# A change to a kernel

A Trainium2 kernel in Tile for eight cores. Each change is traced through the code before it is run; then its result is given, and at the end why.

## The kernel

This version passes the check below. Parts that the changes do not touch are left out, as marked.

~~~python
from contextlib import ExitStack
import numpy as np
import concourse.bass as bass
from concourse import mybir
from concourse.libnrt import PhysicalAddress, get_dma_mask_from_physical, logical_to_physical_core_id
from concourse.masks import make_identity
ALL8 = ("core_a", "core_b", "hbm")
BF = mybir.dt.bfloat16
F32 = mybir.dt.float32
ALU = mybir.AluOpType
ACT = mybir.ActivationFunctionType
AX = mybir.AxisListType
NB = 2
T = 2048
S = 128
H = 1024
QK_W = 1152
F_W = 1288
SCALE = 192 ** (-0.5)
def input_shard_spec():
    return {
        "x": (ALL8, None, None),
# ... lines 23 to 38 left out
def kernel(tc, ins, outs):
# ... lines 40 to 42 left out
    V, A, G, PE = nc.vector, nc.scalar, nc.gpsimd, nc.tensor
    groups = [list(range(8))]
    with ExitStack() as es:
        cst = es.enter_context(tc.sbuf_pool(name="cst", bufs=1))
        frt = es.enter_context(tc.sbuf_pool(name="frt", bufs=1))
        wrk = es.enter_context(tc.sbuf_pool(name="wrk", bufs=2))
        ps = es.enter_context(tc.psum_pool(name="ps", bufs=1))
        pre_es, mid_es = ExitStack(), ExitStack()
        mid = mid_es.enter_context(tc.sbuf_pool(name="mid", bufs=1))
        pre = pre_es.enter_context(tc.sbuf_pool(name="pre", bufs=1, side="right"))
        EG = mybir.EngineType
        es.enter_context(tc.manual_schedule(engines={EG.PE, EG.DVE, EG.Activation, EG.Pool, EG.SP}))
        def bank(i, shape, dtype=F32):
            return ps.tile(shape, dtype, tag=f"k{i}", bufs=1, name=f"k{i}")
        ident = cst.tile([128, 128], BF, name="ident")
        wrm = frt.tile([128, 512], BF, name="wrm")
        V.memset(wrm[:], 0.0)
        cwn = pre.tile([128, 64, 7], BF, name="cwn")
        nc.sync.dma_start(out=cwn[:], in_=ins["L0_tok_conv_in_w"][:, :, :])
        xps, gps = {}, {}
        xp = pre.tile([128, 2056], BF, name="xp")
        V.memset(xp[0:64, 0:3], 0.0)
        V.memset(xp[64:128, 0:2], 0.0)
        V.memset(xp[0:64, 3 + T : 2056], 0.0)
        V.memset(xp[64:128, 2 + T : 2056], 0.0)
        gp = mid.tile([128, 2052], BF, name="gp")
        V.memset(gp[:, 0:2], 0.0)
        V.memset(gp[:, 2050:2052], 0.0)
        for b in range(NB):
            xps[b], gps[b] = xp, gp
        def load_x(b, e0, e1):
            e0.dma_start(out=xp[0:64, 3 : 3 + T], in_=x[b])
            e1.dma_start(out=xp[64:128, 2 : 2 + T], in_=x[b])
        load_x(0, nc.sync, nc.scalar)
        make_identity(nc, ident[:])
        act_warm = cst.tile([128, 1], F32, name="act_warm")
        A.activation(out=act_warm[:], in_=wrm[:, 0:1], func=ACT.Gelu)
        def fill(n, k, w=512):
            t = bank(k, [128, 512])
            for _ in range(n):
                PE.matmul(t[:, 0:w], lhsT=wrm[:, 0:128], rhs=wrm[:, 0:w], start=True, stop=True)
        fill(10, 7, 256)
        prmb = cst.tile([128, 16], BF, name="prmb")
        prm = cst.tile([128, 4], F32, name="prm")
        prg = cst.tile([128, 4], F32, name="prg")
        prd = cst.tile([128, 5], F32, name="prd")
        pww = pre.tile([128, 128], BF, name="pww")
        wqb = pre.tile([128, 3, 768], BF, name="wqb")
        nc.sync.dma_start(out=wqb[:], in_=ins["L0_attn_w_qb"][:, :].rearrange("(c p) n -> p c n", p=128))
        nc.scalar.dma_start(out=pww[:], in_=ins["L0_tok_pw_w"][:, :, 0])
        nc.scalar.dma_start(out=prmb[:, 8:13], in_=ins["L0_tok_dw_w"][:, 0, :])
        wkv = pre.tile([128, 1024], BF, name="wkv")
        nc.sync.dma_start(out=wkv[:], in_=ins["L0_attn_w_kvb"][:, :])
        for i, k in enumerate(["L0_tok_gn1_w", "L0_tok_gn1_b"]):
            nc.scalar.dma_start(out=prmb[:, i : i + 1], in_=ins[k][:].unsqueeze(1))
        nc.scalar.dma_start(out=prmb[:, 13:14], in_=ins["L0_tok_dw_b"][:].unsqueeze(1))
        wo = mid.tile([128, 4, 1024], BF, name="wo")
        nc.sync.dma_start(out=wo[:], in_=ins["L0_attn_w_o"][:, :].rearrange("(h d) o -> d h o", d=128))
        nc.sync.dma_start(out=prmb[:, 7:8], in_=ins["L0_attn_g_kva"][:].unsqueeze(1))
        waq = frt.tile([128, 8, 384], BF, name="waq")
        nc.sync.dma_start(out=waq[:].rearrange("p (j c) n -> p j c n", j=2),
            in_=ins["L0_attn_w_qa"][:, :].rearrange("(j p c) n -> p j c n", j=2, p=128))
        wak = frt.tile([128, 8, 192], BF, name="wak")
        nc.sync.dma_start(out=wak[:].rearrange("p (j c) n -> p j c n", j=2),
            in_=ins["L0_attn_w_kva"][:, :].rearrange("(j p c) n -> p j c n", j=2, p=128))
        tab = cst.tile([128, 384], F32, name="tab")
        nc.sync.dma_start(out=tab[:], in_=nc.inline_tensor(_tables(), name="ropetab")[:, :])
        for i, k in enumerate(["L0_tok_gn2_w", "L0_tok_gn2_b"]):
            nc.sync.dma_start(out=prmb[:, 2 + i : 3 + i], in_=ins[k][:].unsqueeze(1))
        nc.sync.dma_start(out=prmb[:, 4:7], in_=ins["L0_attn_g_qa"][:].rearrange("(c p) -> p c", p=128))
        ones = cst.tile([128, 128], F32, name="ones")
        V.memset(ones[:], 1.0 / 128.0)
        pw_m = cst.tile([128, 8], F32, name="pw_m")
        G.memset(pw_m[:, 0:1], -0.5)
        G.memset(pw_m[:, 1:3], 0.5)
        G.memset(pw_m[:, 5:6], 0.0)
        G.memset(pw_m[:, 6:7], 1e-5)
        G.tensor_copy(out=prd[:], in_=prmb[:, 8:13])
        hs = [cst.tile([128, H], F32, name=f"h{b}") for b in range(NB)]
        qk_mine = [cst.tile([128, QK_W], BF, name=f"qkm{j}") for j in range(2)]
        vo_mine = [cst.tile([128, 2, 1024], BF, name=f"vom{j}") for j in range(2)]
        f_mine = cst.tile([128, F_W], BF, name="fm")
        qk_all = [cst.tile([128, 8, QK_W], BF, name=f"qka{j}") for j in range(2)]
        vo_all = [cst.tile([128, 8, 2, 1024], BF, name=f"voa{j}") for j in range(2)]
        f_all = cst.tile([128, 8, F_W], BF, name="fa")
        cce = ExitStack()
        cc = cce.enter_context(
            tc.collective(replica_groups=groups, shared_outs=[a[:] for a in (qk_all + vo_all + [f_all])], sems=5)
        )
        def send(i, dst, src, pat="R p f -> S p R f"):
            inc = cc.remote_dma_broadcast_einops(dst, src, remote_sem=cc.sems[i], repeat=pat)
            cc.wait_inc(cc.sems[i], inc, acquire=[dst])
        def send_qk(j):
            send(j, qk_all[j][:], qk_mine[j][:])
        def send_vo(j):
            send(2 + j, vo_all[j][:].rearrange("p r a o -> p r (a o)"), vo_mine[j][:].rearrange("p a o -> p (a o)"))
        wts = {}
        def wt_tr(h, k):
            t = bank(k, [128, 5, 128], BF)
            for c in range(3):
                PE.transpose(t[:, c, :], wqb[:, c, 192 * h : 192 * h + 128], ident[:])
            PE.transpose(t[:, 3, :], wkv[:, 256 * h : 256 * h + 128], ident[:])
            PE.transpose(t[:, 4, :], wkv[:, 256 * h + 128 : 256 * h + 256], ident[:])
            wts[h] = ((mid if h == 3 else pre).tile([128, 5, 128], BF, name=f"wt{h}"), t)
        def wt_ev(h, eng):
            wt, t = wts[h]
            (A.copy if eng is A else V.tensor_copy)(out=wt[:], in_=t[:])
        def rope_cols(h):
            j, hh = h // 2, h % 2
            G.tensor_copy(
                out=qk_mine[j][:, 768:1152].rearrange("p (c a q) -> p c a q", c=3, a=2)[:, :, hh, :],
                in_=wqb[:, :, 192 * h + 128 : 192 * h + 192],
            )
        def wqk_mm(h, k):
            wt = wts[h][0]
            t = bank(k, [128, 3, 128])
            for c in range(3):
                PE.matmul(t[:, c, :], lhsT=wt[:, c, :], rhs=wt[:, 3, :], start=True, stop=True)
            wts["m", h] = t
        def wqk_ev(h, eng):
            j, hh = h // 2, h % 2
            (A.copy if eng is A else V.tensor_copy)(
                out=qk_mine[j][:, 384 * hh : 384 * hh + 384].rearrange("p (c q) -> p c q", c=3), in_=wts["m", h][:]
            )
        def vo_mm(h, q, k):
            t = bank(k, [128, 512])
            PE.matmul(t[:], lhsT=wts[h][0][:, 4, :], rhs=wo[:, h, 512 * q : 512 * q + 512], start=True, stop=True)
            wts["v", h, q] = t
        def vo_ev(h, q, eng):
            j, hh = h // 2, h % 2
            dst, t = vo_mine[j][:, hh, 512 * q : 512 * q + 512], wts["v", h, q]
            if eng is A:
                A.activation(out=dst, in_=t[:], func=ACT.Copy, scale=gqa[:, 3:4])
            else:
                V.tensor_scalar(out=dst, in0=t[:], scalar1=gqa[:, 3:4], scalar2=None, op0=ALU.mult)
# ... lines 178 to 191 left out
        def f_tr8(k):
            t = bank(k, [128, 8, 128], BF)
            for c in range(8):
                PE.transpose(t[:, c, :], wb[:, c, :], ident[:])
            A.copy(out=f_mine[:, 0:1024].rearrange("d (p c) -> d c p", c=8), in_=t[:])
        cw = pre.tile([128, 4, 128], BF, name="cw")
        pwk = mid.tile([128, 5, 128], BF, name="pwk")
        pwt = pre.tile([128, 128], BF, name="pwt")
        b2 = cst.tile([128, 1], F32, name="b2")
        gqa = prg[:, 0:4]
        cvs, gst, gsc, s2s = {}, {}, {}, {}
        def conv_mm(b, j, k):
            if j == 0:
                gst[b] = wrk.tile([128, 4, 6], F32, name="gn_st")
            c = bank(k, [128, 512])
            for p in range(4):
                PE.matmul(
                    c[:], lhsT=cw[:, p, :], rhs=xps[b][:, 2 * p + 512 * j : 2 * p + 512 * j + 512], start=p == 0, stop=p == 3
                )
            cvs[b, j] = c
        def conv_st(b, j):
            V.bn_stats(out=gst[b][:, j, :], in_=cvs[b, j][:])
        def pw_mm(b, j, k):
            if j == 0:
                gst[b, 2] = wrk.tile([128, 2, 6], F32, name="gn_st2")
            c = bank(k, [128, 512])
            for t in range(5):
                a0 = t + 1024 * j
                PE.matmul(c[:], lhsT=pwk[:, t, :], rhs=gps[b][:, a0 : a0 + 1023 : 2], start=t == 0, stop=t == 4)
            cvs[b, 4 + j] = c
        def pw_st(b, j):
            V.bn_stats(out=gst[b, 2][:, j, :], in_=cvs[b, 4 + j][:])
        def gn_a(b, st, nch, extra):
            s2 = wrk.tile([128, 2], F32, name="gn_s2")
            V.bn_aggr(out=s2[:], in_=st[:, 0:nch, :].rearrange("p a b -> p (a b)"))
            if extra:
                V.tensor_add(out=s2[:, 0:1], in0=s2[:, 0:1], in1=b2[:])
            V.scalar_tensor_tensor(
                out=s2[:, 1:2], in0=s2[:, 0:1], scalar=s2[:, 0:1], in1=s2[:, 1:2], op0=ALU.mult, op1=ALU.add
            )
            s2s[b] = s2
        def gn_b(b, k, gi, extra, mid=None):
            pm = bank(k, [128, 2])
            PE.matmul(pm[:], lhsT=ones[:], rhs=s2s[b][:], start=True, stop=True)
            m = wrk.tile([128, 2], F32, name="gn_m")
            v = wrk.tile([128, 5], F32, name="gn_v")
# ... lines 238 to 263 left out
            gsc[b] = (v[:, 2:3], v[:, 3:4])
        def gelu1(b, j):
            sc, bi = gsc[b]
            A.activation(out=gps[b][:, 2 + 512 * j : 2 + 512 * j + 512], in_=cvs[b, j][:], func=ACT.Gelu, bias=bi, scale=sc)
        def gelu2(b, j):
            sc, bi = gsc[b]
            A.activation(out=hs[b][:, 512 * j : 512 * j + 512], in_=cvs[b, 4 + j][:], func=ACT.Gelu, bias=bi, scale=sc)
        lns = {}
        def ln_stat(key, src, j):
            if j == 0:
                lns[key] = wrk.tile([128, 2, 6], F32, name="ln_st")
            V.bn_stats(out=lns[key][:, j, :], in_=src[:, 512 * j : 512 * j + 512])
        def ln_r(key):
            mv = wrk.tile([128, 3], F32, name="ln_mv")
            V.bn_aggr(out=mv[:, 0:2], in_=lns[key][:].rearrange("p a b -> p (a b)"))
            V.tensor_scalar(out=mv[:, 1:2], in0=mv[:, 1:2], scalar1=1e-5, scalar2=None, op0=ALU.add)
            G.tensor_tensor(out=mv[:, 2:3], in0=mv[:, 1:2], in1=pw_m[:, 0:1], op=ALU.pow)
            xn = wrk.tile([128, H], BF, name="xn", bufs=1)
            xt = wrk.tile([128, 8, 128], BF, name="xt")
            lns[key] = (mv, xn, xt)
        def ln_n(key, src, j):
            mv, xn, xt = lns[key]
            V.tensor_scalar(
                out=xn[:, 512 * j : 512 * j + 512],
                in0=src[:, 512 * j : 512 * j + 512],
                scalar1=mv[:, 0:1],
                scalar2=mv[:, 2:3],
                op0=ALU.subtract,
                op1=ALU.mult,
            )
        def ln_t(key, q, k, eng):
            mv, xn, xt = lns[key]
            t = bank(k, [128, 4, 128], BF)
            for c in range(4):
                i = 4 * q + c
                src = xn[:, 512 * q + c : 512 * q + c + 509 : 4] if key[0] == "a" else xn[:, 128 * i : 128 * i + 128]
                PE.transpose(t[:, c, :], src, ident[:])
            (A.copy if eng is A else V.tensor_copy)(out=xt[:, 4 * q : 4 * q + 4, :], in_=t[:])
        def ln_t8(key, k):
            mv, xn, xt = lns[key]
            t = bank(k, [128, 8, 128], BF)
            for i in range(8):
                q, c = i // 4, i % 4
                src = xn[:, 512 * q + c : 512 * q + c + 509 : 4] if key[0] == "a" else xn[:, 128 * i : 128 * i + 128]
                PE.transpose(t[:, i, :], src, ident[:])
            A.copy(out=xt[:], in_=t[:])
        qkv = {}
        def qa_mm(b, k0, k1, c0, c1):
            if c0 == 0:
                qkv[b] = (bank(k0, [128, 384]), bank(k1, [128, 192]))
            qa, kv = qkv[b]
            xt = lns["a", b][2]
            for c in range(c0, c1):
                PE.matmul(qa[:], lhsT=xt[:, c, :], rhs=waq[:, c, :], start=c == 0, stop=c == 7)
                PE.matmul(kv[:], lhsT=xt[:, c, :], rhs=wak[:, c, :], start=c == 0, stop=c == 7)
        def kv_mm1(b, k):
            kv = bank(k, [128, 192])
            xt = lns["a", b][2]
            for c in range(8):
                PE.matmul(kv[:], lhsT=xt[:, c, :], rhs=wak[:, c, :], start=c == 0, stop=c == 7)
            kvs = wrk.tile([128, 192], F32, name="kvs", bufs=1)
            A.copy(out=kvs[:], in_=kv[:])
            qkv["kvs"] = kvs
        def qa_mm1(b, k):
            qa = bank(k, [128, 384])
            xt = lns["a", b][2]
            for c in range(8):
                PE.matmul(qa[:], lhsT=xt[:, c, :], rhs=waq[:, c, :], start=c == 0, stop=c == 7)
            qkv[b] = (qa, qkv["kvs"])
        def qa_rms(b):
            qa, kv = qkv[b]
            ss = wrk.tile([128, 2], F32, name="ss")
            dump = wrk.tile([128, 384], BF, name="dump", bufs=1)
            A.activation(out=dump[:], in_=qa[:], func=ACT.Square, scale=384.0 ** (-0.5), accum_out=ss[:, 0:1])
            A.activation(out=dump[:, 0:128], in_=kv[:, 0:128], func=ACT.Square, scale=128.0 ** (-0.5), accum_out=ss[:, 1:2])
            qkv["ss", b] = ss
        def qa_rms2(b):
            qa, kv = qkv[b]
            ss = qkv["ss", b]
            r = wrk.tile([128, 2], F32, name="rr")
            G.tensor_tensor(out=r[:], in0=ss[:], in1=pw_m[:, 1:3], op=ALU.pow)
            if b == 0:
                qa_kk(kv)
            qa_r(b, r, qa, kv)
        def qa_kk(kv):
            kt = wrk.tile([128, 128], F32, name="kt", bufs=1)
            V.tensor_tensor(out=kt[:, 0:64], in0=kv[:, 128:192], in1=tab[:, 0:64], op=ALU.mult)
            V.tensor_tensor(out=kt[:, 64:96], in0=kv[:, 160:192], in1=tab[:, 64:96], op=ALU.mult)
            V.tensor_tensor(out=kt[:, 96:128], in0=kv[:, 128:160], in1=tab[:, 96:128], op=ALU.mult)
            kk = wrk.tile([128, 128], BF, name="kk", bufs=1)
            V.tensor_tensor(out=kk[:, 0:64], in0=kt[:, 0:64], in1=kt[:, 64:128], op=ALU.add)
            G.tensor_copy(out=kk[:, 64:96], in_=kk[:, 32:64])
            G.tensor_scalar(out=kk[:, 96:128], in0=kk[:, 0:32], scalar1=-1.0, scalar2=None, op0=ALU.mult)
            qkv["kk"] = kk
        def qa_r(b, r, qa, kv):
            V.tensor_scalar(out=r[:], in0=r[:], scalar1=1e-6, scalar2=None, op0=ALU.add)
            V.reciprocal(out=r[:], in_=r[:])
            qcn = wrk.tile([128, 384], BF, name="qcn", bufs=1)
            V.tensor_scalar(out=qcn[:], in0=qa[:], scalar1=r[:, 0:1], scalar2=None, op0=ALU.mult)
            kc = cst.tile([128, 128], BF, name=f"kc{b}")
            qkv["kc", b] = (kc, kv, r)
            qkv[b] = (qcn, kc, qkv["kk"])
        def qa_kc(b):
            kc, kv, r = qkv["kc", b]
            A.activation(out=kc[:], in_=kv[:, 0:128], func=ACT.Copy, scale=r[:, 1:2])
        states = {}
        def qa_tr(b, k):
            qcn, kc, kk = qkv[b]
            t = bank(k, [128, 5, 128], BF)
            for c in range(3):
                PE.transpose(t[:, c, :], qcn[:, 128 * c : 128 * c + 128], ident[:])
            PE.transpose(t[:, 3, :], kc[:], ident[:])
            PE.transpose(t[:, 4, :], kk[:], ident[:])
            qct = cst.tile([128, 3, 128], BF, name=f"qct{b}")
            for c in range(3):
                V.tensor_scalar(out=qct[:, c, :], in0=t[:, c, :], scalar1=gqa[:, c : c + 1], scalar2=None, op0=ALU.mult)
            kct = cst.tile([128, 128], BF, name=f"kct{b}")
            A.activation(out=kct[:], in_=t[:, 3, :], func=ACT.Copy, scale=gqa[:, 3:4])
            kkt = cst.tile([128, 128], BF, name=f"kkt{b}")
            A.copy(out=kkt[:], in_=t[:, 4, :])
            states[b] = (qct, kc, kct, kkt)
# ... lines 385 to 390 left out
        V.tensor_copy(out=cw[:, 0:3, :], in_=t[:, 0:3, :])
        V.tensor_copy(out=cw[0:64, 3, :], in_=t[0:64, 3, :])
# ... lines 393 to 397 left out
        PE.transpose(tp[:], pww[:], ident[:])
        A.copy(out=pwt[:], in_=tp[:])
        conv_mm(0, 2, 4)
        conv_st(0, 2)
        conv_mm(0, 3, 5)
        conv_st(0, 3)
        load_x(1, nc.sync, nc.sync)
        wt_tr(0, 0)
        wt_ev(0, A)
        wt_tr(1, 1)
        wt_ev(1, A)
        tb = bank(7, [128, 1])
        PE.matmul(tb[:], lhsT=pwt[:], rhs=prmb[:, 13:14], start=True, stop=True)
        gn_a(0, gst[0], 4, False)
        V.tensor_copy(out=b2[:], in_=tb[:])
        for k in range(5):
            G.tensor_scalar(out=pwk[:, k, :], in0=pwt[:], scalar1=prd[:, k : k + 1], scalar2=None, op0=ALU.mult)
        G.tensor_copy(out=prm[:, 0:2], in_=prmb[:, 0:2])
        def mid0():
            wqk_mm(0, 7)
            wqk_ev(0, V)
        gn_b(0, 6, 0, False, mid0)
        for j in range(4):
            gelu1(0, j)
        wb = frt.tile([128, 8, 128], BF, name="wb")
        nc.scalar.dma_start(out=wb[:], in_=ins["L0_ffn_W_base"][:, :].rearrange("(p c) d -> p c d", p=128))
        la = frt.tile([128, 128], BF, name="la")
        nc.scalar.dma_start(out=la[:], in_=ins["L0_ffn_A"][:, :, :].rearrange("e r f -> (e r) f"))
        lr = frt.tile([8, 128], BF, name="lr")
        nc.scalar.dma_start(out=lr[:], in_=ins["L0_ffn_W_router"][:, :])
        lb = frt.tile([128, 8, 16], BF, name="lb")
        nc.scalar.dma_start(out=lb[:], in_=ins["L0_ffn_B"][:, :, :].rearrange("e o r -> o e r"))
        bb = cst.tile([128, 1024], BF, name="bb")
        nc.scalar.dma_start(out=bb[:], in_=ins["L0_ffn_b_base"][:].partition_broadcast(128))
        wqk_mm(1, 0)
        wqk_ev(1, V)
        rope_cols(0)
        rope_cols(1)
        send_qk(0)
        G.tensor_copy(out=prm[:, 2:4], in_=prmb[:, 2:4])
        G.tensor_copy(out=prg[:], in_=prmb[:, 4:8])
        rope_cols(2)
        rope_cols(3)
        wt_tr(2, 1)
        wt_ev(2, V)
        wt_tr(3, 6)
        wt_ev(3, V)
        fill(7, 7)
        pw_mm(0, 0, 0)
        pw_st(0, 0)
        pw_mm(0, 1, 1)
        pw_st(0, 1)
        wqk_mm(2, 7)
        wqk_ev(2, A)
        wqk_mm(3, 6)
        wqk_ev(3, A)
        gn_a(0, gst[0, 2], 2, True)
        conv_mm(1, 0, 2)
        gn_b(0, 5, 2, True)
        vo_mm(0, 0, 7)
        vo_ev(0, 0, A)
        vo_mm(0, 1, 6)
        vo_ev(0, 1, A)
        conv_st(1, 0)
        conv_mm(1, 1, 3)
        vo_mm(1, 0, 7)
        vo_mm(1, 1, 6)
        gelu2(0, 0)
        gelu2(0, 1)
        vo_ev(1, 0, A)
        vo_ev(1, 1, A)
        ln_stat(("a", 0), hs[0], 0)
        conv_mm(1, 2, 4)
        send_vo(0)
        send_qk(1)
        conv_mm(1, 3, 5)
        ln_stat(("a", 0), hs[0], 1)
        ln_r(("a", 0))
        conv_st(1, 1)
        vo_mm(2, 0, 7)
        vo_ev(2, 0, A)
        vo_mm(2, 1, 6)
        vo_ev(2, 1, A)
        fill(3, 0)
        ln_n(("a", 0), hs[0], 0)
        ln_n(("a", 0), hs[0], 1)
        ln_t(("a", 0), 0, 7, A)
        ln_t(("a", 0), 1, 6, V)
        conv_st(1, 2)
        conv_st(1, 3)
        gn_a(1, gst[1], 4, False)
        qa_mm(0, 0, 1, 0, 6)
        gn_b(1, 7, 0, False)
        qa_mm(0, 0, 1, 6, 8)
        qa_rms(0)
        gelu1(1, 0)
        gelu1(1, 1)
        fill(8, 7)
        qa_rms2(0)
        qa_kc(0)
        gelu1(1, 2)
        qa_tr(0, 6)
        gelu1(1, 3)
        A.activation(out=act_warm[:], in_=wrm[:, 0:1], func=ACT.Exp)
        pw_mm(1, 0, 0)
        pw_st(1, 0)
        G8 = 8
        tl = {}
        def heads(s):
            g = s % G8
            j, m = g // 4, g % 4
            return [(j, 2 * m + i // 2, i % 2) for i in range(4)]
        def step_qk(s, ev=True):
            qct = states[s // G8][0]
            qa_ps = bank(2, [128, 4, 128])
            rp_ps = bank(3, [128, 2, 128])
            hd = heads(s)
            for i in range(2):
                j, r, _ = hd[2 * i]
                for c in range(3):
                    o = 768 + 128 * c
                    PE.matmul(
                        rp_ps[:, i, :], lhsT=qk_all[j][:, r, o : o + 128], rhs=qct[:, c, :], start=c == 0, stop=c == 2
                    )
            for i, (j, r, hh) in enumerate(hd):
                for c in range(3):
                    o = 384 * hh + 128 * c
                    PE.matmul(
                        qa_ps[:, i, :], lhsT=qk_all[j][:, r, o : o + 128], rhs=qct[:, c, :], start=c == 0, stop=c == 2
                    )
            tl["qp", s] = (qa_ps, rp_ps)
            if ev:
                step_qev(s)
        def step_qev(s, lo=0, hi=4):
            qa_ps, rp_ps = tl["qp", s]
            if lo == 0:
                tl["qrp", s] = att.tile([128, 2, 2, 128], BF, name="qrp")
            qrp = tl["qrp", s]
            for e, ab in [(0, 0), (0, 1), (1, 0), (1, 1)][lo:hi]:
                    V.tensor_tensor(
                        out=qrp[64 * ab : 64 * ab + 64, :, e, :],
                        in0=rp_ps[64 * e : 64 * e + 64, :, :],
                        in1=tab[64 * e : 64 * e + 64, 128 + 128 * ab : 256 + 128 * ab]
                        .unsqueeze(1)
                        .to_broadcast([64, 2, 128]),
                        op=ALU.mult,
                    )
            if hi < 4:
                return
            qab = att.tile([128, 4, 128], BF, name="qab")
            A.activation(out=qab[:], in_=qa_ps[:], func=ACT.Copy, scale=SCALE)
            tl["qab", s] = qab
        def step_norm(s):
            mx, pe = tl["mx", s], tl["pe", s]
            rs = att.tile([128, 4], F32, name="rs")
            V.reciprocal(out=rs[:], in_=mx[:, 4:8])
            for i in range(4):
                V.tensor_scalar(out=pe[:, i, :], in0=pe[:, i, :], scalar1=rs[:, i : i + 1], scalar2=None, op0=ALU.mult)
        def step_pt(s):
            pn = tl["pe", s]
            pt_ps = bank(6, [128, 4, 128], BF)
            for i in range(4):
                PE.transpose(pt_ps[:, i, :], pn[:, i, :], ident[:])
            pt = att.tile([128, 4, 128], BF, name="pt")
            (A.copy if 8 <= s <= 10 else V.tensor_copy)(out=pt[:], in_=pt_ps[:])
            tl["pt", s] = pt
        def step_sc(s):
            kct, kkt = states[s // G8][2:4]
            qab, qrp = tl["qab", s], tl["qrp", s]
            sc = bank(4, [128, 4, 128])
            for i in range(4):
                PE.matmul(sc[:, i, :], lhsT=qab[:, i, :], rhs=kct[:], start=True, stop=False)
                PE.matmul(sc[:, i, :], lhsT=qrp[:, i // 2, i % 2, :], rhs=kkt[:], start=False, stop=True)
            mx = att.tile([128, 8], F32, name="mx")
            V.tensor_reduce(out=mx[:, 0:4], in_=sc[:], axis=AX.X, op=ALU.max, negate=True)
            tl["mx", s] = mx
            tl["sc", s] = sc
        def step_pv(s):
            kc = states[s // G8][1]
            oc_ps = bank(7, [128, 4, 128])
            PE.matmul(oc_ps[:], lhsT=kc[:], rhs=tl["pt", s][:], start=True, stop=True)
            oc = att.tile([128, 4, 128], BF, name="oc")
            A.copy(out=oc[:], in_=oc_ps[:])
            tl["oc", s] = oc
        def step_exp(s):
            mx, sc = tl["mx", s], tl["sc", s]
            pe = att.tile([128, 4, 128], BF, name="pe")
            for i in range(4):
                A.activation(
                    out=pe[:, i, :], in_=sc[:, i, :], func=ACT.Exp, bias=mx[:, i : i + 1], scale=1.0, accum_out=mx[:, 4 + i : 5 + i]
                )
            tl["pe", s] = pe
        def step_wo(s, idx=(0, 1, 2, 3), qfirst=False):
            g = s % G8
            if g == 0 and 0 in idx:
                tl["acc", s // G8] = [bank(q, [128, 512]) for q in range(2)]
            acc = tl["acc", s // G8]
            oc = tl["oc", s]
            order = [(i, q) for i in idx for q in range(2)]
            if qfirst:
                order.sort(key=lambda t: t[1])
            hd = heads(s)
            for i, q in order:
                    j, r, hh = hd[i]
                    PE.matmul(
                        acc[q][:],
                        lhsT=oc[:, i, :],
                        rhs=vo_all[j][:, r, hh, 512 * q : 512 * q + 512],
                        start=(g == 0 and i == 0),
                        stop=(g == G8 - 1 and i == 3),
                    )
        h2s = {}
        def f_add(b, q):
            if q == 0:
                h2s[b] = ffn.tile([128, H], F32, name="h2")
            s = slice(512 * q, 512 * q + 512)
            V.tensor_tensor(out=h2s[b][:, s], in0=tl["acc", b][q][:], in1=hs[b][:, s], op=ALU.add)
        def f_bias(b):
            G.tensor_tensor(out=h2s[b][:], in0=h2s[b][:], in1=bb[:], op=ALU.add)
        def f_lo(b, k):
# ... lines 618 to 621 left out
            lg = ffn.tile([128, 136], F32, name="lg", bufs=1)
            V.tensor_copy(out=lg[:], in_=lo[:])
            tl["lg", b] = lg
        def f_router(b):
            lo = tl["lg", b]
            lg = lo[:, 128:136]
            m8 = ffn.tile([128, 8], F32, name="m8")
            V.max(out=m8[:], in_=lg)
            nm = ffn.tile([128, 1], F32, name="nm")
            V.tensor_scalar(out=nm[:], in0=m8[:, 0:1], scalar1=-1.0, scalar2=None, op0=ALU.mult)
            e8 = ffn.tile([128, 8], F32, name="e8")
            A.activation(out=e8[:], in_=lg, func=ACT.Exp, bias=nm[:], scale=1.0)
            tl["rt", b] = (lg, m8, e8)
        def f_router2(b):
            lo = tl["lg", b]
            lg, m8, e8 = tl["rt", b]
            em = ffn.tile([128, 8], F32, name="em")
            sm = ffn.tile([128, 1], F32, name="sm")
# ... lines 640 to 644 left out
            hw = ffn.tile([128, 8, 16], BF, name="hw", bufs=1)
# ... lines 646 to 652 left out
        def f_hwt(b, k):
            t = bank(k, [128, 128], BF)
            PE.transpose(t[:], tl["hw", b][:].rearrange("p e r -> p (e r)"), ident[:])
            hwt = ffn.tile([128, 128], BF, name="hwt", bufs=1)
            A.copy(out=hwt[:], in_=t[:])
            tl["hwt", b] = hwt
            tl["ob", b] = ffn.tile([128, H], BF, name="ob")
# ... lines 660 to 673 left out
        def gather(b, q):
# ... lines 675 to 677 left out
            for arm in tc.SwitchCoreId([EG.Pool, EG.SP], n=128):
# ... lines 679 to 690 left out
                if r == 0:
                    c2.wait_inc(sem, sum(m.bit_count() for m in masks), acquire=[d])
                    nc.sync.dma_start(out=outv[b][:, :, cols], in_=d)
        la1, lf0, lf1 = ("a", 1), ("f", 0), ("f", 1)
        def nop():
            pass
        side_a = {
            3: lambda: ln_t8(la1, 5),
            4: lambda: kv_mm1(1, 5),
            5: lambda: (qa_mm1(1, 5), qa_rms(1)),
            7: lambda: qa_tr(1, 5),
            8: lambda: f_tr8(5),
            9: lambda: f_tr(2, 5),
            12: lambda: ln_t8(lf0, 5),
            13: lambda: f_lo(0, 5),
            15: lambda: f_hwt(0, 5),
        }
        side_b = {
            1: lambda: (ln_stat(la1, hs[1], 0), ln_stat(la1, hs[1], 1), ln_r(la1)),
            2: lambda: (ln_n(la1, hs[1], 0), ln_n(la1, hs[1], 1)),
            4: lambda: qa_kk(qkv["kvs"]),
            6: lambda: (qa_rms2(1), qa_kc(1)),
            9: lambda: (f_add(0, 0), f_add(0, 1), send(4, f_all[:], f_mine[:]), cce.close()),
            10: lambda: (ln_stat(lf0, h2s[0], 0), ln_stat(lf0, h2s[0], 1), ln_r(lf0)),
            11: lambda: (ln_n(lf0, h2s[0], 0), ln_n(lf0, h2s[0], 1), f_bias(0)),
            13: lambda: f_router(0),
            14: lambda: f_router2(0),
        }
        dsts = [
            a[:].rearrange(pat)[:, 0:8192].rearrange("p (q r f) -> p q r f", q=2, r=8)
            for a, pat in ((qk_all[0], "p r f -> p (r f)"), (vo_all[0], "p r a o -> p (r a o)"))
        ]
        pre_es.close()
        att = es.enter_context(tc.sbuf_pool(name="att", bufs=2, side="right", reuse_waits="tile"))
        step_qk(0)
        vo_mm(3, 0, 7)
        vo_ev(3, 0, A)
        vo_mm(3, 1, 6)
        vo_ev(3, 1, A)
        pw_mm(1, 1, 1)
        step_sc(0)
        step_exp(0)
        send_vo(1)
        mid_es.close()
        ffn = es.enter_context(tc.sbuf_pool(name="ffn", bufs=2, reuse_waits="tile"))
        pw_st(1, 1)
        gn_a(1, gst[1, 2], 2, True)
        step_qk(1, False)
        step_qev(1, 0, 1)
        gn_b(1, 5, 2, True, lambda: step_qev(1, 1, 3))
        step_qev(1, 3, 4)
        gelu2(1, 0)
        gelu2(1, 1)
        step_norm(0)
        step_pt(0)
        step_sc(1)
        step_pv(0)
        step_exp(1)
        side_b[1]()
        for s in range(2, 16):
            step_qk(s)
            step_norm(s - 1)
            step_wo(s - 2)
            side_a.get(s, nop)()
            step_pt(s - 1)
            step_sc(s)
            step_pv(s - 1)
            step_exp(s)
            side_b.get(s, nop)()
        oes = ExitStack()
        c2 = oes.enter_context(tc.collective(replica_groups=groups, shared_outs=dsts, sems=4, stream="o"))
# ... lines 762 to 799 left out
~~~

## The check

Each version is built for the chip and then run in the instruction-level simulator with its race detector on. The run must end, and the outputs must be finite and agree with the reference within bounds. A version can fail by a data race, a semaphore race, a deadlock, NaN or inf, wrong values, a read of memory that it has not written, or a refusal by the build. The simulator fills memory that was never written with NaN and refuses most reads of bytes that still belong to an earlier tile. Tile gives a tile its slot at its first write; tiles of one tag take their slots in the order in which the code first writes them, while other ready work may be reordered; a deadlock over slots is found when the kernel is built. The race detector takes semaphore waits and drains, with what follows from them, as order. Queue order serves between TensorE's matmuls and transposes, except in the row-tile case below; on another engine it does not order a compute instruction's write after an earlier compute instruction's read, whatever the distance. It also counts as data races, when nothing orders them, two engines on one PSUM bank and 32-partition quadrant, reads included; two matmuls from different row tiles of one tiling mode into one bank and quadrant; and two Pool instructions in which different Q7 cores both read or both write the same 16 partitions, the cores being counted from each operand's start partition. A wait on an engine's compute instruction covers its earlier compute instructions. Most reads of SBUF or PSUM bytes last written under another tensor's name are refused, padding included.

## Change 1, to the kernel above

~~~diff
--- before.py
+++ after.py
@@ -60,19 +60,22 @@
         cwn = pre.tile([128, 64, 7], BF, name="cwn")
         nc.sync.dma_start(out=cwn[:], in_=ins["L0_tok_conv_in_w"][:, :, :])
         xps, gps = {}, {}
-        xp = pre.tile([128, 2056], BF, name="xp")
-        V.memset(xp[0:64, 0:3], 0.0)
-        V.memset(xp[64:128, 0:2], 0.0)
-        V.memset(xp[0:64, 3 + T : 2056], 0.0)
-        V.memset(xp[64:128, 2 + T : 2056], 0.0)
+        vo1t = cst.tile([128, 2056], BF, name="vom1")
+        for b in range(NB):
+            xp = pre.tile([128, 2056], BF, name="xp") if b == 0 else vo1t
+            V.memset(xp[0:64, 0:3], 0.0)
+            V.memset(xp[64:128, 0:2], 0.0)
+            V.memset(xp[0:64, 3 + T : 2056], 0.0)
+            V.memset(xp[64:128, 2 + T : 2056], 0.0)
+            xps[b] = xp
         gp = mid.tile([128, 2052], BF, name="gp")
         V.memset(gp[:, 0:2], 0.0)
         V.memset(gp[:, 2050:2052], 0.0)
         for b in range(NB):
-            xps[b], gps[b] = xp, gp
+            gps[b] = gp
         def load_x(b, e0, e1):
-            e0.dma_start(out=xp[0:64, 3 : 3 + T], in_=x[b])
-            e1.dma_start(out=xp[64:128, 2 : 2 + T], in_=x[b])
+            e0.dma_start(out=xps[b][0:64, 3 : 3 + T], in_=x[b])
+            e1.dma_start(out=xps[b][64:128, 2 : 2 + T], in_=x[b])
         load_x(0, nc.sync, nc.scalar)
         make_identity(nc, ident[:])
         act_warm = cst.tile([128, 1], F32, name="act_warm")
@@ -96,8 +99,7 @@
         for i, k in enumerate(["L0_tok_gn1_w", "L0_tok_gn1_b"]):
             nc.scalar.dma_start(out=prmb[:, i : i + 1], in_=ins[k][:].unsqueeze(1))
         nc.scalar.dma_start(out=prmb[:, 13:14], in_=ins["L0_tok_dw_b"][:].unsqueeze(1))
-        wo = mid.tile([128, 4, 1024], BF, name="wo")
-        nc.sync.dma_start(out=wo[:], in_=ins["L0_attn_w_o"][:, :].rearrange("(h d) o -> d h o", d=128))
+        load_x(1, nc.sync, nc.sync)
         nc.sync.dma_start(out=prmb[:, 7:8], in_=ins["L0_attn_g_kva"][:].unsqueeze(1))
         waq = frt.tile([128, 8, 384], BF, name="waq")
         nc.sync.dma_start(out=waq[:].rearrange("p (j c) n -> p j c n", j=2),
@@ -105,6 +107,8 @@
         wak = frt.tile([128, 8, 192], BF, name="wak")
         nc.sync.dma_start(out=wak[:].rearrange("p (j c) n -> p j c n", j=2),
             in_=ins["L0_attn_w_kva"][:, :].rearrange("(j p c) n -> p j c n", j=2, p=128))
+        wo = mid.tile([128, 4, 1024], BF, name="wo")
+        nc.sync.dma_start(out=wo[:], in_=ins["L0_attn_w_o"][:, :].rearrange("(h d) o -> d h o", d=128))
         tab = cst.tile([128, 384], F32, name="tab")
         nc.sync.dma_start(out=tab[:], in_=nc.inline_tensor(_tables(), name="ropetab")[:, :])
         for i, k in enumerate(["L0_tok_gn2_w", "L0_tok_gn2_b"]):
@@ -118,9 +122,9 @@
         G.memset(pw_m[:, 5:6], 0.0)
         G.memset(pw_m[:, 6:7], 1e-5)
         G.tensor_copy(out=prd[:], in_=prmb[:, 8:13])
-        hs = [cst.tile([128, H], F32, name=f"h{b}") for b in range(NB)]
+        hs = [cst.tile([128, H], (BF, F32)[b], name=f"h{b}") for b in range(NB)]
         qk_mine = [cst.tile([128, QK_W], BF, name=f"qkm{j}") for j in range(2)]
-        vo_mine = [cst.tile([128, 2, 1024], BF, name=f"vom{j}") for j in range(2)]
+        vo_mine = [cst.tile([128, 2, 1024], BF, name="vom0")[:], vo1t[:, 0:2048].rearrange("p (a o) -> p a o", a=2)]
         f_mine = cst.tile([128, F_W], BF, name="fm")
         qk_all = [cst.tile([128, 8, QK_W], BF, name=f"qka{j}") for j in range(2)]
         vo_all = [cst.tile([128, 8, 2, 1024], BF, name=f"voa{j}") for j in range(2)]
@@ -135,7 +139,7 @@
         def send_qk(j):
             send(j, qk_all[j][:], qk_mine[j][:])
         def send_vo(j):
-            send(2 + j, vo_all[j][:].rearrange("p r a o -> p r (a o)"), vo_mine[j][:].rearrange("p a o -> p (a o)"))
+            send(2 + j, vo_all[j][:].rearrange("p r a o -> p r (a o)"), vo_mine[j].rearrange("p a o -> p (a o)"))
         wts = {}
         def wt_tr(h, k):
             t = bank(k, [128, 5, 128], BF)
@@ -143,7 +147,7 @@
                 PE.transpose(t[:, c, :], wqb[:, c, 192 * h : 192 * h + 128], ident[:])
             PE.transpose(t[:, 3, :], wkv[:, 256 * h : 256 * h + 128], ident[:])
             PE.transpose(t[:, 4, :], wkv[:, 256 * h + 128 : 256 * h + 256], ident[:])
-            wts[h] = ((mid if h == 3 else pre).tile([128, 5, 128], BF, name=f"wt{h}"), t)
+            wts[h] = ((mid if h >= 2 else pre).tile([128, 5, 128], BF, name=f"wt{h}"), t)
         def wt_ev(h, eng):
             wt, t = wts[h]
             (A.copy if eng is A else V.tensor_copy)(out=wt[:], in_=t[:])
@@ -267,8 +271,49 @@
             A.activation(out=gps[b][:, 2 + 512 * j : 2 + 512 * j + 512], in_=cvs[b, j][:], func=ACT.Gelu, bias=bi, scale=sc)
         def gelu2(b, j):
             sc, bi = gsc[b]
-            A.activation(out=hs[b][:, 512 * j : 512 * j + 512], in_=cvs[b, 4 + j][:], func=ACT.Gelu, bias=bi, scale=sc)
+            o = hs[b][:, 512 * j : 512 * j + 512]
+            if b == 0:
+                A.activation(out=o, in_=cvs[b, 4 + j][:], func=ACT.Gelu, bias=bi, scale=sc, accum_out=l0[:, j : j + 1])
+            else:
+                A.activation(out=o, in_=o, func=ACT.Gelu, bias=bi, scale=sc)
+        def raw2(b, j, eng):
+            (A.copy if eng is A else V.tensor_copy)(out=hs[b][:, 512 * j : 512 * j + 512], in_=cvs[b, 4 + j][:])
+        l0 = cst.tile([128, 8], F32, name="l0")
+        wsb = mid.tile([128, 576], F32, name="wsb")
+        onb = pre.tile([128, 128], BF, name="onb")
+        G.memset(onb[:], 1.0)
+        def wsum(k0, k1):
+            t0, t1 = bank(k0, [128, 384]), bank(k1, [128, 192])
+            for c in range(8):
+                PE.matmul(t0[:], lhsT=onb[:], rhs=waq[:, c, :], start=c == 0, stop=c == 7)
+                PE.matmul(t1[:], lhsT=onb[:], rhs=wak[:, c, :], start=c == 0, stop=c == 7)
+            cvs["w"] = t0, t1
+        def wsum_ev():
+            t0, t1 = cvs["w"]
+            V.tensor_copy(out=wsb[:, 0:384], in_=t0[:])
+            V.tensor_copy(out=wsb[:, 384:576], in_=t1[:])
+        def l0_mean():
+            V.tensor_scalar(
+                out=l0[:, 3:4], in0=l0[:, 0:1], scalar1=l0[:, 1:2], scalar2=1.0 / 1024.0, op0=ALU.add, op1=ALU.mult
+            )
+        def l0_sq():
+            xn = wrk.tile([128, H], BF, name="xn", bufs=1)
+            A.activation(out=xn[:], in_=hs[0][:], func=ACT.Square, scale=1.0 / 32.0, accum_out=l0[:, 2:3])
+        def l0_rstd():
+            V.scalar_tensor_tensor(
+                out=l0[:, 4:5], in0=l0[:, 3:4], scalar=l0[:, 3:4], in1=l0[:, 2:3], op0=ALU.mult, op1=ALU.subtract, reverse1=True
+            )
+            V.tensor_scalar(out=l0[:, 4:5], in0=l0[:, 4:5], scalar1=1e-5, scalar2=None, op0=ALU.add)
+            G.tensor_tensor(out=l0[:, 5:6], in0=l0[:, 4:5], in1=pw_m[:, 0:1], op=ALU.pow)
         lns = {}
+        def l0_t(q, k, eng):
+            if q == 0:
+                lns["a", 0] = (None, None, wrk.tile([128, 8, 128], BF, name="xt"))
+            xt = lns["a", 0][2]
+            t = bank(k, [128, 4, 128], BF)
+            for c in range(4):
+                PE.transpose(t[:, c, :], hs[0][:, 512 * q + c : 512 * q + c + 509 : 4], ident[:])
+            (A.copy if eng is A else V.tensor_copy)(out=xt[:, 4 * q : 4 * q + 4, :], in_=t[:])
         def ln_stat(key, src, j):
             if j == 0:
                 lns[key] = wrk.tile([128, 2, 6], F32, name="ln_st")
@@ -342,8 +387,6 @@
             ss = qkv["ss", b]
             r = wrk.tile([128, 2], F32, name="rr")
             G.tensor_tensor(out=r[:], in0=ss[:], in1=pw_m[:, 1:3], op=ALU.pow)
-            if b == 0:
-                qa_kk(kv)
             qa_r(b, r, qa, kv)
         def qa_kk(kv):
             kt = wrk.tile([128, 128], F32, name="kt", bufs=1)
@@ -367,6 +410,66 @@
             kc, kv, r = qkv["kc", b]
             A.activation(out=kc[:], in_=kv[:, 0:128], func=ACT.Copy, scale=r[:, 1:2])
         states = {}
+        rq = cst.tile([128, 2], F32, name="rq")
+        def z_qa():
+            qa, kv = qkv[0]
+            qcn = wrk.tile([128, 384], BF, name="qcn", bufs=1)
+            V.scalar_tensor_tensor(
+                out=qcn[:], in0=wsb[:, 0:384], scalar=l0[:, 3:4], in1=qa[:], op0=ALU.mult, op1=ALU.subtract, reverse1=True
+            )
+            kvs = wrk.tile([128, 192], F32, name="kvs", bufs=1)
+            V.scalar_tensor_tensor(
+                out=kvs[:], in0=wsb[:, 384:576], scalar=l0[:, 3:4], in1=kv[:], op0=ALU.mult, op1=ALU.subtract, reverse1=True
+            )
+            qkv["z"] = qcn, kvs
+        def z_sq():
+            qcn, kvs = qkv["z"]
+            ss = wrk.tile([128, 2], F32, name="ss")
+            dump = wrk.tile([128, 384], BF, name="dump", bufs=1)
+            A.activation(out=dump[:], in_=qcn[:], func=ACT.Square, scale=384.0 ** (-0.5), accum_out=ss[:, 0:1])
+            A.activation(out=dump[:, 0:128], in_=kvs[:, 0:128], func=ACT.Square, scale=128.0 ** (-0.5), accum_out=ss[:, 1:2])
+            G.tensor_tensor(out=rq[:], in0=ss[:], in1=pw_m[:, 1:3], op=ALU.pow)
+        def z_qt(k):
+            qcn, kvs = qkv["z"]
+            t = bank(k, [128, 3, 128], BF)
+            for c in range(3):
+                PE.transpose(t[:, c, :], qcn[:, 128 * c : 128 * c + 128], ident[:])
+            qct = cst.tile([128, 3, 128], BF, name="qct0")
+            for c in range(3):
+                V.tensor_scalar(out=qct[:, c, :], in0=t[:, c, :], scalar1=gqa[:, c : c + 1], scalar2=None, op0=ALU.mult)
+            states[0] = (qct,)
+        def z_kk():
+            qcn, kv = qkv["z"]
+            rstd = l0[:, 5:6]
+            kt = wrk.tile([128, 128], F32, name="kt", bufs=1)
+            for o, i, n in ((0, 128, 64), (64, 160, 32), (96, 128, 32)):
+                V.scalar_tensor_tensor(
+                    out=kt[:, o : o + n], in0=kv[:, i : i + n], scalar=rstd, in1=tab[:, o : o + n], op0=ALU.mult, op1=ALU.mult
+                )
+            kk = wrk.tile([128, 128], BF, name="kk", bufs=1)
+            V.tensor_tensor(out=kk[:, 0:64], in0=kt[:, 0:64], in1=kt[:, 64:128], op=ALU.add)
+            G.tensor_copy(out=kk[:, 64:96], in_=kk[:, 32:64])
+            G.tensor_scalar(out=kk[:, 96:128], in0=kk[:, 0:32], scalar1=-1.0, scalar2=None, op0=ALU.mult)
+            qkv["kk"] = kk
+        def z_r():
+            rstd = l0[:, 5:6]
+            V.tensor_scalar(out=rq[:], in0=rq[:], scalar1=rstd, scalar2=1e-6, op0=ALU.mult, op1=ALU.add)
+            V.reciprocal(out=rq[:], in_=rq[:])
+            V.tensor_scalar(out=rq[:], in0=rq[:], scalar1=rstd, scalar2=None, op0=ALU.mult)
+        def z_kc():
+            kc = cst.tile([128, 128], BF, name="kc0")
+            A.activation(out=kc[:], in_=qkv["z"][1][:, 0:128], func=ACT.Copy, scale=rq[:, 1:2])
+            qkv["kc0"] = kc
+        def z_kt(k):
+            kc, kk = qkv["kc0"], qkv["kk"]
+            t = bank(k, [128, 2, 128], BF)
+            PE.transpose(t[:, 0, :], kc[:], ident[:])
+            PE.transpose(t[:, 1, :], kk[:], ident[:])
+            kct = cst.tile([128, 128], BF, name="kct0")
+            A.activation(out=kct[:], in_=t[:, 0, :], func=ACT.Copy, scale=gqa[:, 3:4])
+            kkt = cst.tile([128, 128], BF, name="kkt0")
+            A.copy(out=kkt[:], in_=t[:, 1, :])
+            states[0] = states[0] + (kc, kct, kkt)
         def qa_tr(b, k):
             qcn, kc, kk = qkv[b]
             t = bank(k, [128, 5, 128], BF)
@@ -401,22 +504,23 @@
         conv_st(0, 2)
         conv_mm(0, 3, 5)
         conv_st(0, 3)
-        load_x(1, nc.sync, nc.sync)
-        wt_tr(0, 0)
+        wt_tr(0, 6)
         wt_ev(0, A)
-        wt_tr(1, 1)
+        wt_tr(1, 7)
         wt_ev(1, A)
-        tb = bank(7, [128, 1])
-        PE.matmul(tb[:], lhsT=pwt[:], rhs=prmb[:, 13:14], start=True, stop=True)
+        fill(2, 1)
         gn_a(0, gst[0], 4, False)
-        V.tensor_copy(out=b2[:], in_=tb[:])
         for k in range(5):
             G.tensor_scalar(out=pwk[:, k, :], in0=pwt[:], scalar1=prd[:, k : k + 1], scalar2=None, op0=ALU.mult)
         G.tensor_copy(out=prm[:, 0:2], in_=prmb[:, 0:2])
-        def mid0():
-            wqk_mm(0, 7)
-            wqk_ev(0, V)
-        gn_b(0, 6, 0, False, mid0)
+        gn_b(0, 1, 0, False)
+        wqk_mm(0, 6)
+        wqk_ev(0, A)
+        wqk_mm(1, 7)
+        wqk_ev(1, A)
+        rope_cols(0)
+        rope_cols(1)
+        send_qk(0)
         for j in range(4):
             gelu1(0, j)
         wb = frt.tile([128, 8, 128], BF, name="wb")
@@ -429,78 +533,58 @@
         nc.scalar.dma_start(out=lb[:], in_=ins["L0_ffn_B"][:, :, :].rearrange("e o r -> o e r"))
         bb = cst.tile([128, 1024], BF, name="bb")
         nc.scalar.dma_start(out=bb[:], in_=ins["L0_ffn_b_base"][:].partition_broadcast(128))
-        wqk_mm(1, 0)
-        wqk_ev(1, V)
-        rope_cols(0)
-        rope_cols(1)
-        send_qk(0)
+        conv_mm(1, 0, 0)
+        tb = bank(1, [128, 1])
+        PE.matmul(tb[:], lhsT=pwt[:], rhs=prmb[:, 13:14], start=True, stop=True)
+        V.tensor_copy(out=b2[:], in_=tb[:])
         G.tensor_copy(out=prm[:, 2:4], in_=prmb[:, 2:4])
         G.tensor_copy(out=prg[:], in_=prmb[:, 4:8])
+        wsum(6, 7)
+        conv_st(1, 0)
+        wsum_ev()
         rope_cols(2)
         rope_cols(3)
-        wt_tr(2, 1)
-        wt_ev(2, V)
-        wt_tr(3, 6)
-        wt_ev(3, V)
-        fill(7, 7)
-        pw_mm(0, 0, 0)
+        pw_mm(0, 0, 2)
         pw_st(0, 0)
-        pw_mm(0, 1, 1)
+        pw_mm(0, 1, 3)
         pw_st(0, 1)
-        wqk_mm(2, 7)
-        wqk_ev(2, A)
-        wqk_mm(3, 6)
-        wqk_ev(3, A)
+        vo_mm(0, 0, 6)
+        vo_ev(0, 0, A)
+        vo_mm(0, 1, 7)
+        vo_ev(0, 1, A)
+        vo_mm(1, 0, 4)
+        vo_ev(1, 0, A)
+        vo_mm(1, 1, 5)
+        vo_ev(1, 1, A)
+        send_vo(0)
         gn_a(0, gst[0, 2], 2, True)
-        conv_mm(1, 0, 2)
-        gn_b(0, 5, 2, True)
-        vo_mm(0, 0, 7)
-        vo_ev(0, 0, A)
-        vo_mm(0, 1, 6)
-        vo_ev(0, 1, A)
-        conv_st(1, 0)
-        conv_mm(1, 1, 3)
-        vo_mm(1, 0, 7)
-        vo_mm(1, 1, 6)
+        gn_b(0, 6, 2, True)
+        conv_mm(1, 1, 1)
+        conv_st(1, 1)
+        conv_mm(1, 2, 4)
+        conv_st(1, 2)
+        conv_mm(1, 3, 5)
         gelu2(0, 0)
         gelu2(0, 1)
-        vo_ev(1, 0, A)
-        vo_ev(1, 1, A)
-        ln_stat(("a", 0), hs[0], 0)
-        conv_mm(1, 2, 4)
-        send_vo(0)
-        send_qk(1)
-        conv_mm(1, 3, 5)
-        ln_stat(("a", 0), hs[0], 1)
-        ln_r(("a", 0))
-        conv_st(1, 1)
-        vo_mm(2, 0, 7)
-        vo_ev(2, 0, A)
-        vo_mm(2, 1, 6)
-        vo_ev(2, 1, A)
-        fill(3, 0)
-        ln_n(("a", 0), hs[0], 0)
-        ln_n(("a", 0), hs[0], 1)
-        ln_t(("a", 0), 0, 7, A)
-        ln_t(("a", 0), 1, 6, V)
-        conv_st(1, 2)
+        l0_mean()
+        l0_t(0, 6, A)
+        l0_t(1, 7, A)
         conv_st(1, 3)
         gn_a(1, gst[1], 4, False)
-        qa_mm(0, 0, 1, 0, 6)
-        gn_b(1, 7, 0, False)
-        qa_mm(0, 0, 1, 6, 8)
-        qa_rms(0)
+        qa_mm(0, 2, 3, 0, 3)
+        gn_b(1, 6, 0, False)
+        qa_mm(0, 2, 3, 3, 8)
+        l0_sq()
+        l0_rstd()
         gelu1(1, 0)
         gelu1(1, 1)
-        fill(8, 7)
-        qa_rms2(0)
-        qa_kc(0)
+        z_qa()
+        z_sq()
+        z_qt(7)
+        z_kk()
+        z_r()
         gelu1(1, 2)
-        qa_tr(0, 6)
-        gelu1(1, 3)
-        A.activation(out=act_warm[:], in_=wrm[:, 0:1], func=ACT.Exp)
-        pw_mm(1, 0, 0)
-        pw_st(1, 0)
+        z_kc()
         G8 = 8
         tl = {}
         def heads(s):
@@ -528,6 +612,13 @@
             tl["qp", s] = (qa_ps, rp_ps)
             if ev:
                 step_qev(s)
+        def step_qab(s, eng):
+            qab = att.tile([128, 4, 128], BF, name="qab")
+            if eng is A:
+                A.activation(out=qab[:], in_=tl["qp", s][0][:], func=ACT.Copy, scale=SCALE)
+            else:
+                V.tensor_scalar(out=qab[:], in0=tl["qp", s][0][:], scalar1=SCALE, scalar2=None, op0=ALU.mult)
+            tl["qab", s] = qab
         def step_qev(s, lo=0, hi=4):
             qa_ps, rp_ps = tl["qp", s]
             if lo == 0:
@@ -544,9 +635,7 @@
                     )
             if hi < 4:
                 return
-            qab = att.tile([128, 4, 128], BF, name="qab")
-            A.activation(out=qab[:], in_=qa_ps[:], func=ACT.Copy, scale=SCALE)
-            tl["qab", s] = qab
+            step_qab(s, V if s == 3 else A)
         def step_norm(s):
             mx, pe = tl["mx", s], tl["pe", s]
             rs = att.tile([128, 4], F32, name="rs")
@@ -570,6 +659,8 @@
                 PE.matmul(sc[:, i, :], lhsT=qrp[:, i // 2, i % 2, :], rhs=kkt[:], start=False, stop=True)
             mx = att.tile([128, 8], F32, name="mx")
             V.tensor_reduce(out=mx[:, 0:4], in_=sc[:], axis=AX.X, op=ALU.max, negate=True)
+            if s < G8:
+                V.tensor_scalar(out=mx[:, 0:4], in0=mx[:, 0:4], scalar1=rq[:, 0:1], scalar2=None, op0=ALU.mult)
             tl["mx", s] = mx
             tl["sc", s] = sc
         def step_pv(s):
@@ -577,14 +668,14 @@
             oc_ps = bank(7, [128, 4, 128])
             PE.matmul(oc_ps[:], lhsT=kc[:], rhs=tl["pt", s][:], start=True, stop=True)
             oc = att.tile([128, 4, 128], BF, name="oc")
-            A.copy(out=oc[:], in_=oc_ps[:])
+            (V.tensor_copy if s == 2 else A.copy)(out=oc[:], in_=oc_ps[:])
             tl["oc", s] = oc
         def step_exp(s):
             mx, sc = tl["mx", s], tl["sc", s]
             pe = att.tile([128, 4, 128], BF, name="pe")
             for i in range(4):
                 A.activation(
-                    out=pe[:, i, :], in_=sc[:, i, :], func=ACT.Exp, bias=mx[:, i : i + 1], scale=1.0, accum_out=mx[:, 4 + i : 5 + i]
+                    out=pe[:, i, :], in_=sc[:, i, :], func=ACT.Exp, bias=mx[:, i : i + 1], scale=rq[:, 0:1] if s < G8 else 1.0, accum_out=mx[:, 4 + i : 5 + i]
                 )
             tl["pe", s] = pe
         def step_wo(s, idx=(0, 1, 2, 3), qfirst=False):
@@ -694,10 +785,18 @@
         la1, lf0, lf1 = ("a", 1), ("f", 0), ("f", 1)
         def nop():
             pass
+        def open_ffn():
+            nonlocal ffn
+            mid_es.close()
+            ffn = es.enter_context(tc.sbuf_pool(name="ffn", bufs=2, reuse_waits="tile"))
+        ffn = None
+        side_0 = {
+            6: lambda: kv_mm1(1, 5),
+            8: open_ffn,
+        }
         side_a = {
-            3: lambda: ln_t8(la1, 5),
-            4: lambda: kv_mm1(1, 5),
-            5: lambda: (qa_mm1(1, 5), qa_rms(1)),
+            5: lambda: ln_t8(la1, 5),
+            6: lambda: (qa_mm1(1, 5), qa_rms(1)),
             7: lambda: qa_tr(1, 5),
             8: lambda: f_tr8(5),
             9: lambda: f_tr(2, 5),
@@ -706,10 +805,14 @@
             15: lambda: f_hwt(0, 5),
         }
         side_b = {
-            1: lambda: (ln_stat(la1, hs[1], 0), ln_stat(la1, hs[1], 1), ln_r(la1)),
-            2: lambda: (ln_n(la1, hs[1], 0), ln_n(la1, hs[1], 1)),
-            4: lambda: qa_kk(qkv["kvs"]),
-            6: lambda: (qa_rms2(1), qa_kc(1)),
+            2: lambda: (
+                gelu2(1, 0),
+                gelu2(1, 1),
+                A.activation(out=act_warm[:], in_=wrm[:, 0:1], func=ACT.Exp),
+            ),
+            3: lambda: (ln_stat(la1, hs[1], 0), ln_stat(la1, hs[1], 1), ln_r(la1)),
+            4: lambda: (ln_n(la1, hs[1], 0), ln_n(la1, hs[1], 1)),
+            6: lambda: (qa_kk(qkv["kvs"]), qa_rms2(1), qa_kc(1)),
             9: lambda: (f_add(0, 0), f_add(0, 1), send(4, f_all[:], f_mine[:]), cce.close()),
             10: lambda: (ln_stat(lf0, h2s[0], 0), ln_stat(lf0, h2s[0], 1), ln_r(lf0)),
             11: lambda: (ln_n(lf0, h2s[0], 0), ln_n(lf0, h2s[0], 1), f_bias(0)),
@@ -723,34 +826,46 @@
         pre_es.close()
         att = es.enter_context(tc.sbuf_pool(name="att", bufs=2, side="right", reuse_waits="tile"))
         step_qk(0)
-        vo_mm(3, 0, 7)
-        vo_ev(3, 0, A)
-        vo_mm(3, 1, 6)
-        vo_ev(3, 1, A)
+        z_kt(6)
+        pw_mm(1, 0, 0)
+        gelu1(1, 3)
+        A.activation(out=act_warm[:], in_=wrm[:, 0:1], func=ACT.Exp)
+        step_sc(0)
         pw_mm(1, 1, 1)
-        step_sc(0)
+        pw_st(1, 0)
+        step_qk(1)
+        wt_tr(2, 5)
+        wt_ev(2, A)
         step_exp(0)
-        send_vo(1)
-        mid_es.close()
-        ffn = es.enter_context(tc.sbuf_pool(name="ffn", bufs=2, reuse_waits="tile"))
+        wt_tr(3, 7)
+        wt_ev(3, A)
+        raw2(1, 0, A)
+        raw2(1, 1, A)
+        wqk_mm(2, 5)
+        wqk_ev(2, A)
+        step_norm(0)
         pw_st(1, 1)
         gn_a(1, gst[1, 2], 2, True)
-        step_qk(1, False)
-        step_qev(1, 0, 1)
-        gn_b(1, 5, 2, True, lambda: step_qev(1, 1, 3))
-        step_qev(1, 3, 4)
-        gelu2(1, 0)
-        gelu2(1, 1)
-        step_norm(0)
         step_pt(0)
         step_sc(1)
         step_pv(0)
         step_exp(1)
-        side_b[1]()
+        wqk_mm(3, 5)
+        wqk_ev(3, A)
+        send_qk(1)
+        gn_b(1, 5, 2, True)
         for s in range(2, 16):
+            side_0.get(s, nop)()
             step_qk(s)
             step_norm(s - 1)
             step_wo(s - 2)
+            if s in (2, 3):
+                vo_mm(s, 0, 5)
+                vo_ev(s, 0, V)
+                vo_mm(s, 1, 5)
+                vo_ev(s, 1, V)
+                if s == 3:
+                    send_vo(1)
             side_a.get(s, nop)()
             step_pt(s - 1)
             step_sc(s)
~~~

### Trace

1. The diff, hunk by hunk.
 - `xp`: batch 1 gets its own buffer, `vo1t` (cst, named `vom1`, 2056 BF = 4112 bytes). `load_x` indexes `xps[b]`.
 - `load_x(1)` moves early. The `wo` load moves behind `wak`.
 - `hs[0]` becomes BF. `vo_mine` becomes two APs, the second over `vo1t[:, 0:2048]`. `send_vo` follows.
 - `wt_tr`: wt2 now lives in `mid`.
 - New helpers: `raw2`, `l0` (cst), `wsb` (mid), `onb` (pre), `wsum`, `l0_*`, `z_*`, `rq`. `qa_rms2` loses its `qa_kk` call.
 - Front schedule: banks are renumbered, and the early `wt_tr(2/3)`, `wqk(2/3)`, `vo(2)` and `send_qk(1)` are gone.
 - Attention helpers: `step_qab`, the `rq` scale in `step_sc` and `step_exp`, and an engine choice in `step_pv`.
 - Side tables: `open_ffn` at s = 8, the layer-norm work of batch 1 two steps later.
 - After `pre_es.close()`: `z_kt(6)`, `pw_mm(1,*)`, `wt_tr(2,5)`, `wt_tr(3,7)`, `wqk_mm(2/3,5)`, `send_qk(1)`; in the loop, `vo_mm(2/3)` and `send_vo(1)`.

2. `vo1t`. Do the conv of batch 1 and the vo output collide? `conv_mm(1, 0..3)` reads columns up to 2*3 + 1536 + 512 = 2054, which the memsets and the DMAs write under the same tile name. `vo_ev(2,0)` and `vo_ev(3,*)` first write it in loop trips s = 2 and 3, after the last conv. Tile tracks this as a write after a read. `send_vo(1)` comes after the four writes. It closes.

3. Conv and pw banks. conv(1,0) uses bank 0, conv(1,1) bank 1, conv(1,2) bank 4, conv(1,3) bank 5. gelu1(1,0) and gelu1(1,1) are issued before `pw_mm(1,0,0)` and `pw_mm(1,1,1)`. gelu1(1,2) is issued before `step_sc(0)` takes bank 4. gelu1(1,3) comes after `step_qk(0)` and before `wt_tr(2,5)`. `pw_mm(1,0)` reads gp columns 0 to 1026, and column 1026 comes from gelu1(1,2), already issued. `raw2` and `pw_st` free banks 0 and 1 before `step_wo(0)` at s = 2. The bank order closes.

4. Batch-0 arithmetic. `qa_mm(0,2,3,..)` works on unnormalised h. `z_qa` forms qa - mean*colsum, with `wsb` from a matmul by `onb` of ones, so the row sum is right on all partitions. `l0_sq` uses scale 1/32, squared 1/1024, so column 2 holds E[h²], and `l0_rstd` subtracts mean². `z_sq` yields sqrt of the mean square; `z_r` computes rstd/(rstd*sqrt + 1e-6), the normaliser. The q factor `rq[:,0:1]` multiplies the scores per query row, in the negated maximum and in the exp scale alike. `z_kk` applies rstd. The values agree on paper. Each `scalar_tensor_tensor` here has at most one PSUM tensor input, which the Trainium skill's PSUM page permits. Part of `gn_b` is left out; nothing here turns on it.

5. Slots of single-buffer tags. `kvs` is written by `z_qa`, last read by `z_kc`, and rewritten by `kv_mm1` at s = 6. `xn` is written by `l0_sq`, then by `ln_n` at s = 4. `kk` is written by `z_kk`, read by `z_kt`, and rewritten by `qa_kk` at s = 6. Each last read precedes the next first write. No cycle appears here.

6. Pool lifetimes for `mid`. wt2, wt3, `wo`, `pwk` and `gp` are in `mid`, closed by `open_ffn` at s = 8. `vo_mm(3,*)` at s = 3 is the last reader of `wo` and wt3. `ffn` is first used at s = 9. `nonlocal ffn` binds within `kernel`. It closes.

7. Pool lifetimes for `pre`. Which tiles does the code after `pre_es.close()` still read? `z_kt` reads cst and wrk tiles, and `pw_mm` reads `mid` tiles. `wt_tr(2, 5)` runs `PE.transpose(t[:, c, :], wqb[:, c, 192 * h : ...], ident[:])` and then reads `wkv[:, 256 * h : ...]`. Were these moved to another pool? The lines between the first hunk and the `wo` hunk are unchanged: `wqb = pre.tile([128, 3, 768], BF, name="wqb")` and `wkv = pre.tile([128, 1024], BF, name="wkv")`. Only the destination `wt2` was moved to `mid`.

8. In the old order, `wt_tr(2,1)` and `wt_tr(3,6)` stood far before `pre_es.close()`. Now the order is `pre_es.close()`, `att = ... side="right"`, `step_qk(0)`, `step_sc(0)`, `step_qk(1)`, `wt_tr(2,5)`, `step_exp(0)`, `wt_tr(3,7)`. Both transposes read tiles of a closed pool whose range has been handed to `att` on the same side.

9. Do the bytes meet? The printed `pre` tiles are cwn 896, xp 4112, pww 256, wqb 4608, wkv 2048, wt0 and wt1 2560, cw 1024, pwt 256 and onb 256: about 16 KB. `att` holds two slots each of qrp, qab, pe, pt and oc at 1024 bytes, plus mx and rs: about 10.4 KB. Any placement of 10.4 KB inside that 16 KB range overlaps the 6.6 KB of wqb and wkv at some point. Before `wt_tr(2,5)` the two qrp and two qab slots (4 KB) and an mx have been written. Whether these first slots fall on wqb depends on the layout inside the pool. Laid upward from the low end of a right-aligned `att`, they start about 5.6 KB into `pre`, inside wqb; laid from the other end, they fall on cwn and xp.

10. Could tracking rescue the read? A release that waited for these late accessors would hold back an overlapping `att` write until `wt_tr` has run. On PE, `wt_tr(2,5)` stands behind `step_sc(0)`, which needs qab(0); with qab on wqb that would be a cycle. With the release taken at the close, the late reads find bytes that belong to qrp or qab, or tiles already given up. Only a layout where the early slots miss wqb and wkv, with late accesses accepted, gets through.

11. The rest. `rope_cols(2)` and `rope_cols(3)` stand before the close, as do the `wsum` reads of `onb` and the last conv's reads of `cw`. Only wqb and wkv are read late.

12. Weighing. The arithmetic, banks and `mid` lifetimes hold. The fault met first is the read of `wqb` and `wkv` by `wt_tr(2)` and `wt_tr(3)` after their pool was closed and its range reused by `att`. The forecast is a refused read of given-up bytes. A refusal by the build or a slot deadlock is the next likeliest form of the same fault, and a lucky layout is the remaining chance of a pass.

Verdict before the run: it reads memory that it has not written, or goes out of bounds (chance of passing: 17 in 100).

### Result

The version deadlocked.

~~~text
concourse.bass_interp.DeadlockException: Deadlock detected!
Core 0, ins I-503, BassTilePoolBoundary (release boundary of pool pre) from kernel.py::826 deadlocked waiting for instruction I-597, InstMatmult from kernel.py::147 to complete in instruction I-503
Core 0, ins I-503, BassTilePoolBoundary (release boundary of pool pre) from kernel.py::826 deadlocked waiting for instruction I-610, InstMatmult from kernel.py::147 to complete in instruction I-503
Core 0, ins I-503, BassTilePoolBoundary (release boundary of pool pre) from kernel.py::826 deadlocked waiting for instruction I-600, InstMatmult from kernel.py::148 to complete in instruction I-503
Core 0, ins I-503, BassTilePoolBoundary (release boundary of pool pre) from kernel.py::826 deadlocked waiting for instruction I-613, InstMatmult from kernel.py::148 to complete in instruction I-503
Core 0, ins I-503, BassTilePoolBoundary (release boundary of pool pre) from kernels/tile_
~~~

## Trying a fix

Steps 7, 8 and 10 found this. Line 826, `pre_es.close()`, is boundary I-503. I-597 and I-610 are `wqb` transposes at line 147, I-600 and I-613 `wkv` transposes at 148. The cut message shows the wait form. A repair must place both `wt_tr` calls before the close.

~~~diff
--- before.py
+++ after.py
@@ -586,4 +586,8 @@
         gelu1(1, 2)
         z_kc()
+        wt_tr(2, 0)
+        wt_ev(2, A)
+        wt_tr(3, 1)
+        wt_ev(3, A)
         G8 = 8
         tl = {}
@@ -835,9 +839,5 @@
         pw_st(1, 0)
         step_qk(1)
-        wt_tr(2, 5)
-        wt_ev(2, A)
         step_exp(0)
-        wt_tr(3, 7)
-        wt_ev(3, A)
         raw2(1, 0, A)
         raw2(1, 1, A)
~~~

No printed access to a `pre` tile now follows the close. Banks 0 and 1 are free after `gelu1(1, 0)` and `gelu1(1, 1)`, and both `wt_ev` calls empty them before `pw_mm(1, 0, 0)` and `pw_mm(1, 1, 1)`. No pool grows, since wt2 and wt3 already lie in `mid`. The risk left is a fault that the deadlock hid: the new batch-0 arithmetic, the late `mid` close or left-out lines. Chance of passing: 80 in 100.

The patched version passed the check.

The pass confirms that taking both `wt_tr` calls from behind the close is enough; the ring's other half and step 9's layout stay untested, and the patched version was not run on a chip. It cures the fault. It gives up the transposes' place among the first attention steps. "A repair must place both `wt_tr` calls before the close" is too strong: with `wqb` and `wkv` in a longer-lived pool, if they fit, the close of `pre` would have no such reads to wait for.

## Why change 1 failed

The rule is that a pool's release waits for all accessors of its tiles, those traced after the close included, so none may stand behind work that needs the release. The message shows it. Before the change, `wt_tr(2, 1)` and `wt_tr(3, 6)` stood far ahead of `pre_es.close()`, and `manual_schedule` kept them there. The ring likely closes through `att`.

On a chip. The build stops while the instructions are being ordered, so no program exists and nothing reaches a chip.

The trace in hindsight. Steps 7 and 8 found the place, but step 8's "whose range has been handed to `att`" is false: the boundary that releases `pre` was still waiting for these reads. Step 10 saw that a release waiting for the late accessors could be a cycle, but tied this to qab lying "on wqb", and kept a release "taken at the close" as the other case, which the message rules out. Step 9 likewise made the outcome depend on the layout inside the pool. Step 12 then chose a refused read.

What was assumed without checking is that a closed pool may give up its bytes regardless of later accesses. The printed `manual_schedule(engines={EG.PE, ...})` keeps PE's order, with `step_sc(0)` ahead of `wt_tr(2, 5)`. With a release that depends on all accessors, that points to a deadlock rather than a refused read. Neither the message nor the pass of the patched version shows whether the layout weighed in step 9 took part in the ring.

Step 5's "No cycle appears here" looked at tag slots only.

To carry over. When a manually scheduled kernel moves work past a pool's `close()`, list every tile the moved calls read, sources as well as destinations; any that is still in the closed pool makes its release wait for those later calls, which is a deadlock, not a stale read, once they stand behind work that needs the release.
